# A change to a kernel

A Trainium2 kernel in raw Bass. Each change is traced through the code before it is run; then its result is given, and at the end why.

## The inputs

From the reference program:

~~~python
kernel_name = 'mk_cond_resid_d4_seqx_r8_019a22'
~~~

The reference program's inputs, by name, type and shape:

~~~text
x: float32 [32, 32, 512]
itok_B_0_15: int32 [32]
itok_Bx16_0_63: int32 [32, 16]
itok_B_207_1644: int32 [32]
itok_B_0_30: int32 [32]
itok_B_0_7: int32 [32]
L0_cond_weight: float32 [16, 512, 512]
L1_cond_Wq: float32 [4096, 512]
L1_cond_Wk: float32 [1024, 512]
L1_cond_Wv: float32 [1024, 512]
L1_cond_Wo: float32 [512, 4096]
L1_cond_q_norm_w: float32 [128]
L1_cond_k_norm_w: float32 [128]
L1_cond_k_cache: float32 [64, 32, 8, 128]
L1_cond_v_cache: float32 [64, 32, 8, 128]
L2_cond_weights: float32 [32, 32, 32]
L3_cond_W: float32 [512, 512]
L3_cond_Wr: float32 [8, 512]
L3_cond_A: float32 [8, 16, 512]
L3_cond_B: float32 [8, 512, 16]
~~~

## The kernel

This version passes the check below. Parts that the changes do not touch are left out, as marked.

~~~python
from contextlib import ExitStack
import numpy as np
import concourse.bass as bass
from concourse import mybir
F32 = mybir.dt.float32
F32R = mybir.dt.float32r
I32 = mybir.dt.int32
U32 = mybir.dt.uint32
ALU = mybir.AluOpType
ACT = mybir.ActivationFunctionType
AX_X = mybir.AxisListType.X
SP_ENGINE = mybir.EngineType.SP
P = 128
NB, SEQ, HID = 32, 32, 512
D, HQ, HK = 128, 32, 8
G = HQ // HK
PAGES, PSIZE, NPP = 64, 32, 16
L = NPP * PSIZE
KEYS = L + SEQ
NCH = L // P + 1
TB = P // SEQ
NT = NB // TB
KC = HID // P
QKV_BLOCKS = (HQ + 2 * HK) * D // HID
QK_BLOCKS = (HQ + HK) * D // HID
Q_BLOCKS = HQ * D // HID
QK_ROW = QK_BLOCKS * P
Q_COLS = Q_BLOCKS * P
SLOTS = NPP + 1
E, R = 8, 16
ER = E * R
SCALE = 1.0 / float(np.sqrt(D))
EPS = 1e-6
LANG_BIAS = 5.0
SCALING = 2.0
MASKED = -1e30
C_IDENT, C_FREQ, C_KEY, C_EXPERT, C_TOKEN = 0, P, P + D // 2, P + D // 2 + L, P + D // 2 + L + E
C_ALL = C_TOKEN + 1
TURN_A = 6.28125
TURN_B = float(np.round((2 * np.pi - TURN_A) * 2.0**21) / 2.0**21)
TURN_C = float(np.float32(2 * np.pi - TURN_A - TURN_B))
ROUND = 1.5 * 2.0**23
SIN_LIMIT = 3.1415925
def after_start(value):
    return not isinstance(value, int) or value > 0
def build(nc, x_tok, x_feat, adapter, pages, lens, subject, language, w0, wqkv, wo, kcache, vcache,
          q_w, k_w, w2, w3, a3, b3, consts, out):
    qk_dram = nc.dram_tensor("qk_scratch", (NB, D, QK_ROW), F32).ap()
    v_dram = nc.dram_tensor("v_scratch", (NB * SEQ, HK * D), F32).ap()
    o_dram = nc.dram_tensor("o_scratch", (NB, D, HQ * SEQ), F32).ap()
    x1_dram = nc.dram_tensor("x1_scratch", (NB * SEQ, HID), F32).ap()
    ctx = ExitStack()
    stage_a, stage_b, stage_c = ExitStack(), ExitStack(), ExitStack()
    with ctx:
        def sem(name):
            return ctx.enter_context(nc.semaphore(name))
        def keep(name, shape, dt=F32):
            return ctx.enter_context(nc.sbuf_tensor(name, shape, dt))
# ... lines 59 to 66 left out
        pages_all = keep("pages_all", [P, NB * NPP], I32)
# ... lines 68 to 72 left out
        def sa(name, shape, dt=F32):
            return stage_a.enter_context(nc.sbuf_tensor(name, shape, dt))
        def pa(name):
            return stage_a.enter_context(nc.psum_tensor(name, [P, HID], F32))
# ... lines 77 to 79 left out
        x1 = sa("x1", [P, 2, HID])
        w_raw = sa("w_raw", [P, 2, KC * HID])
# ... lines 82 to 84 left out
        staged = sa("staged", [P, 2, HID])
# ... lines 86 to 103 left out
        x1t_ps, _ = pa("x1t_ps"), pa("unused_ps")
        proj_ps = [pa(f"proj_ps{i}") for i in range(2)]
        stage_a.close()
        def sb(name, shape, dt=F32):
            return stage_b.enter_context(nc.sbuf_tensor(name, shape, dt))
        kt = sb("kt", [P, 2, SLOTS, HK * PSIZE])
        vt = sb("vt", [P, 2, NCH, HK * D])
        q_raw = sb("q_raw", [P, 2, Q_COLS])
# ... lines 112 to 122 left out
        s_ps = stage_b.enter_context(nc.psum_tensor("s_ps", [P, 2 * HID], F32))
        pt_ps = [stage_b.enter_context(nc.psum_tensor(f"pt_ps{i}", [P, 2 * HID], F32)) for i in range(2)]
        o_ps = [stage_b.enter_context(nc.psum_tensor(f"o_ps{i}", [P, HID], F32)) for i in range(2)]
        stage_b.close()
        SPLIT = (SLOTS + 1) // 2 * PSIZE
        scores_ps = s_ps[:, HID - SPLIT:HID - SPLIT + KEYS]
        def sc(name, shape, dt=F32):
            return stage_c.enter_context(nc.sbuf_tensor(name, shape, dt))
# ... lines 131 to 153 left out
        acc = [stage_c.enter_context(nc.psum_tensor(f"acc{i}", [P, HID], F32)) for i in range(NT)]
        stage_c.close()
        def gated_ps(t):
            return acc[NT - 2 + t // 4][:, t % 4 * P:(t % 4 + 1) * P]
        s_const = sem("s_const")
        s_l0in = [sem(f"s_l0in{i}") for i in range(2)]
        s_x1out = sem("s_x1out")
        s_wraw = [sem(f"s_wraw{i}") for i in range(2)]
        s_stored = [sem(f"s_stored{i}") for i in range(2)]
        s_vstored = [sem(f"s_vstored{i}") for i in range(2)]
        s_index = sem("s_index")
        s_table = sem("s_table")
        s_angle = sem("s_angle")
        s_trig = sem("s_trig")
        s_l0 = sem("s_l0")
        s_x1 = sem("s_x1")
        s_x1turn = sem("s_x1turn")
        s_x1hi = sem("s_x1hi")
        s_x1lo = sem("s_x1lo")
        s_whi = sem("s_whi")
        s_wlo = sem("s_wlo")
        s_proj = sem("s_proj")
        s_square = sem("s_square")
        s_cross = sem("s_cross")
# ... lines 178 to 182 left out
        s_staged = sem("s_staged")
        s_blank = sem("s_blank")
        s_q = [sem(f"s_q{i}") for i in range(2)]
        s_k = [sem(f"s_k{i}") for i in range(2)]
# ... lines 187 to 225 left out
        N_CONST = 8
        QK_UNITS, UNITS = QK_BLOCKS * NT, QKV_BLOCKS * NT
        BODY = 2 * NT
        PAIRS, TP = NB * HK, TB * HK
        K_DMAS = NPP + 1
        Q_SPLITS = (3, 4)
        HEADS = 2 * G
        def last_sequence(t, n):
            return isinstance(t, int) and TB * t + n // HK + 1 >= NB
        block = ctx.enter_context(nc.Block())
        @block.sync
        def _(sp):
# ... lines 238 to 240 left out
            sp.dma_start(lens_all[:, :], lens.partition_broadcast(P)).then_inc(s_const, 16)
            sp.dma_start(pages_all[:, :], pages.partition_broadcast(P)).then_inc(s_const, 16)
            sp.dma_start(lang_all[:, :], language.partition_broadcast(P)).then_inc(s_const, 16)
            sp.dma_start(qk_w[:, 0, :], q_w.partition_broadcast(P)).then_inc(s_const, 16)
            sp.dma_start(qk_w[:, 1, :], k_w.partition_broadcast(P)).then_inc(s_const, 16)
            sp.wait_ge(s_const, 16 * N_CONST)
            for t in range(NT):
                c = t % 2
                if t >= 2:
                    sp.wait_ge(s_l0, t - 1)
                    sp.wait_ge(s_x1, t - 1)
                sp.dma_start(x0t[:, c], x_feat[:, :, t * P:(t + 1) * P]).then_inc(s_l0in[c], 16)
                sp.dma_start(x0[:, c], x_tok[t * P:(t + 1) * P, :]).then_inc(s_l0in[c], 16)
                for b in range(TB):
                    a = sp.value_load(adapter_sb[0:1, TB * t + b:TB * t + b + 1], min_val=0,
                                      max_val=w0.shape[0] - 1)
                    sp.dma_start(w0_sb[:, c, b], w0[bass.ds(a, 1)].rearrange("o p c n -> (o p) c n"))\
                      .then_inc(s_l0in[c], 16)
                if t < 2:
                    sp.dma_start(w_raw[:, t], wqkv[t]).then_inc(s_wraw[t], 16)
                if t >= 1:
                    sp.wait_ge(s_x1, t)
                    sp.dma_start(x1_dram[(t - 1) * P:t * P, :], x1[:, (t - 1) % 2]).then_inc(s_x1out, 16)
            sp.wait_ge(s_x1, NT)
            sp.dma_start(x1_dram[(NT - 1) * P:NT * P, :], x1[:, (NT - 1) % 2]).then_inc(s_x1out, 16)
            def load_w(j, c):
                sp.wait_ge(s_wlo, j - 1)
                sp.dma_start(w_raw[:, c:c + 1], wqkv[bass.ds(j, 1)].rearrange("o p n -> p o n"))\
                  .then_inc(s_wraw[c], 16)
            def load_new(b, c):
                qk = qk_dram[bass.ds(b, 1)].rearrange("o d n -> (o d) n")
                sp.dma_start(q_raw[:, c], qk[:, 0:Q_COLS]).then_inc(s_q[c], 16)
                sp.dma_start(kt[:, c, NPP], qk[:, Q_COLS:]).then_inc(s_k[c], 16)
            def load_pages(b, c, with_new=False):
                _, page = nc.values_load_multi_w_load_instructions(
                    pages_all[0:1, bass.ds(b * NPP, NPP)], engines=[SP_ENGINE], min_val=0,
                    max_val=PAGES - 1)
                if with_new:
                    load_new(b, c)
                for j in range(NPP):
                    sp.dma_start(kt[:, c, j], kcache[bass.ds(page[j], 1)].rearrange("o d n -> (o d) n"))\
                      .then_inc(s_k[c], 16)
            load_w(2, 0)
            sp.wait_ge(s_l0, NT)
            load_pages(0, 0)
            load_pages(1, 1)
            def units(i):
                for n in range(BODY):
                    t, c = n % NT, n % 2
                    sp.wait_ge(s_staged, BODY * i + n + 1)
                    dst = qk_dram[TB * t:TB * t + TB, :, bass.ds((2 * i + n // NT) * P, P)]
                    sp.dma_start(dst.rearrange("b d n -> d b n"),
                                 staged[:, c].rearrange("d (b n) -> d b n", b=TB))\
                      .then_inc(s_stored[c], 16)
                    if n == 1:
                        load_w(2 * i + 3, 1)
                    if n == NT + 1 and not (isinstance(i, int) and 2 * i + 4 >= QKV_BLOCKS):
                        load_w(2 * i + 4, 0)
            with sp.Fori(0, QK_BLOCKS // 2 - 1) as i:
                units(i)
            units(QK_BLOCKS // 2 - 1)
            def load_new_v(b, c):
                sp.dma_start(vt[0:SEQ, c, NCH - 1], v_dram[bass.ds(b * SEQ, SEQ), :]).then_inc(s_vnew[c], 16)
            for u in range(QK_UNITS, UNITS):
                t, h, c = u % NT, u // NT - QK_BLOCKS, u % 2
                sp.wait_ge(s_square, u + 1)
                sp.dma_start(v_dram[t * P:(t + 1) * P, h * HID:(h + 1) * HID], square[:, c])\
                  .then_inc(s_vstored[c], 16)
                if u == QK_UNITS + 4:
                    for c in range(2):
                        sp.wait_ge(s_stored[c], 16 * QK_UNITS // 2)
                    sp.wait_ge(s_wlo, QKV_BLOCKS)
                    load_new(0, 0)
                    load_new(1, 1)
            for c in range(2):
                sp.wait_ge(s_vstored[c], 16 * (UNITS - QK_UNITS) // 2)
            load_new_v(0, 0)
            load_new_v(1, 1)
            def store_o(b, c):
                sp.wait_ge(s_o, HK * (b + 1))
                sp.dma_start(o_dram[bass.ds(b, 1)].rearrange("o d n -> (o d) n"),
                             o_sb[:, c].rearrange("d k n -> d (k n)")).then_inc(s_ostored[c], 16)
            def tile(t):
                for m in range(TB):
                    b, c = TB * t + m, m % 2
                    if isinstance(t, int) and b < 2:
                        continue
                    sp.wait_ge(s_klo, HK * (b - 1))
                    load_pages(b, c, with_new=True)
                    store_o(b - 2, c)
                    sp.wait_ge(s_pv, HK * (b - 1))
                    load_new_v(b, c)
# ... lines 333 to 335 left out
            def load_wo(k, c):
                sp.dma_start(wo_raw[c][:, :, :], wo[:, bass.ds(k * G, G), :]).then_inc(s_oin[c], 16)
            def load_heads(k, c):
                sp.dma_start(o_raw[c][:, :, :], o_dram[:, :, bass.ds(k * P, P)].rearrange("b d n -> d b n"))\
                  .then_inc(s_oin[c], 16)
# ... lines 341 to 343 left out
            load_wo(0, 0)
            for half in range(2):
                ks = slice(half * HK // 2, (half + 1) * HK // 2)
                sp.wait_ge(s_o, HK * (NB - 1) + ks.stop)
                sp.dma_start(o_dram[NB - 1, :, ks.start * P:ks.stop * P],
                             o_sb[:, 1, ks].rearrange("d k n -> d (k n)")).then_inc(s_ostored[1], 16)
                if half == 0:
                    sp.wait_ge(s_ostored[0], 16 * NB // 2)
                    sp.wait_ge(s_ostored[1], 16 * NB // 2)
                    load_heads(0, 0)
            sp.wait_ge(s_ostored[1], 16 * (NB // 2 + 1))
            load_wo(1, 1)
            load_heads(1, 1)
            sp.dma_start(w3_sb[:, :, :], w3).then_inc(s_late, 16)
            sp.dma_start(a3_sb[:, :, :], a3).then_inc(s_late, 16)
            sp.dma_start(b3_sb[:, :], b3).then_inc(s_late, 16)
            sp.wait_ge(s_x1out, 16 * NT)
            sp.dma_start(res1[:, :, :], x1_dram.rearrange("(t p) n -> p t n", p=P)).then_inc(s_late, 16)
            sp.wait_ge(s_w2blank, 1)
            for t in range(NT):
                _, subj = nc.values_load_multi_w_load_instructions(
                    subject_sb[0:1, t * TB:(t + 1) * TB], engines=[SP_ENGINE], min_val=0,
                    max_val=w2.shape[0] - 1)
                for b in range(TB):
                    q = slice(SEQ * b, SEQ * b + SEQ)
                    sp.dma_start(w2_sb[q, t, q], w2[bass.ds(subj[b], 1)].rearrange("o c d -> (o c) d"))\
                      .then_inc(s_late2, 16)
            with sp.Fori(1, HK // 2) as i:
                for c in range(2):
                    sp.wait_ge(s_olo, HEADS * (i - 1) + G * (c + 1))
# ... lines 374 to 380 left out
        def _(pool):
            pool.memset(minus_half[:, :], -0.5)
            def rows_of(b):
                pool.tensor_copy(v_now[:, :], v_rows[:, bass.ds(b * (NCH - 1), NCH - 1)])
                pool.drain()
            def gather(c, j):
                pool.indirect_dma_start(vt[:, c, j], None, vcache,
                                        bass.IndirectOffsetOnAxis(ap=v_now[:, j:j + 1], axis=0))\
                    .then_inc(s_v[c], 16)
            def units(i):
                for n in range(BODY):
                    u, c, r = BODY * i + n, n % 2, n % 4
                    pool.wait_ge(s_cross, u + 1)
                    pool.wait_ge(s_sumsq, u + 1)
                    pool.tensor_tensor(straight[:, r], straight[:, r], crossed[:, c], ALU.add)\
                        .then_inc(s_rot, 1)
                    pool.tensor_scalar(meansq[:, r], sumsq[:, r], 1.0 / D, EPS, ALU.mult, ALU.add)
                    pool.drain()
                    pool.tensor_tensor(rstd[:, r], meansq[:, r], minus_half[:, :], ALU.pow)\
                        .then_inc(s_rstd, 1)
            pool.wait_ge(s_index, 1)
            pool.wait_ge(s_x1lo, NT)
            pool.wait_ge(s_x1out, 16 * NT)
            for c in range(2):
                if c == 1:
                    pool.wait_ge(s_v[0], 16 * (NCH - 1))
                rows_of(c)
                for j in range(NCH - 1):
                    gather(c, j)
            with pool.Fori(0, QK_BLOCKS // 2) as i:
                units(i)
            def tile(t):
                for n in range(TP):
                    p, r = TP * t + n, n % 4
                    m = n // HK + 1
                    j = n % HK - (HK - NCH + 1)
                    fetch = not (isinstance(t, int) and TB * t + m in (1, NB))
                    if fetch and j == -1:
                        pool.wait_ge(s_v[(m + 1) % 2], 16 * (NCH - 1) * (2 * t + (m + 1) // 2))
                    if fetch and j == 0:
                        pool.wait_ge(s_pv, HK * (TB * t + m - 1))
                    pool.wait_ge(s_inv, p + 1)
                    pool.tensor_tensor(probs[:, r, 0:KEYS], probs[:, r, 0:KEYS],
                                       inverse[:, r:r + 1].to_broadcast([P, KEYS]), ALU.mult)\
                        .then_inc(s_norm, 1)
                    if fetch and j == -1:
                        rows_of(TB * t + m)
                    if fetch and j >= 0:
                        gather(m % 2, j)
            tile(0)
            with pool.Fori(1, NT - 1) as t:
                tile(t)
            tile(NT - 1)
        @block.scalar
        def _(act):
            act.wait_ge(s_angle, 1)
            act.activation(straight[:, 0], reduced[0], ACT.Sin).then_inc(s_trig, 1)
            act.activation(straight[:, 1], reduced[1], ACT.Sin).then_inc(s_trig, 1)
            act.activation(straight[:, 2], reduced[1], ACT.Sin, scale=-1.0).then_inc(s_trig, 1)
            def split_w(j, c, landed):
                act.wait_ge(s_wraw[c], 16 * landed)
                if after_start(NT * (j - 1)):
                    act.wait_ge(s_proj, NT * (j - 1))
                act.activation(w_hi[:, c], w_raw[:, c], ACT.Copy).then_inc(s_whi, 1)
            for t in range(NT):
                act.wait_ge(s_x1turn, t + 1)
                act.activation(x1t_hi[:, :, t * P:(t + 1) * P],
                               x1t_ps[:, :].rearrange("p (c n) -> p c n", c=KC), ACT.Copy)\
                   .then_inc(s_x1hi, 1)
                if t == 0:
                    split_w(0, 0, 1)
            def scale(u, n):
                act.wait_ge(s_rstd, u + 1)
                if after_start(u - 1):
                    act.wait_ge(s_turned, u - 1)
                for g in range(G):
                    last = act.activation(rotated[:, n % 2, g * D:(g + 1) * D],
                                          straight[:, n % 4, g * D:(g + 1) * D], ACT.Copy,
                                          scale=rstd[:, n % 4, g:g + 1])
                last.then_inc(s_scaled, 1)
            def stage(u, n, rounds):
                if after_start(rounds):
                    act.wait_ge(s_stored[n % 2], 16 * rounds)
                act.wait_ge(s_turned, u + 1)
                act.activation(staged[:, n % 2].rearrange("d (b g s) -> d g b s", b=TB, g=G),
                               turn_ps[n % 2][:, :].rearrange("d (g b s) -> d g b s", b=TB, g=G),
                               ACT.Copy).then_inc(s_staged, 1)
            def units(i):
                first, last = isinstance(i, int) and i == 0, isinstance(i, int) and i == QK_BLOCKS // 2
                for n in range(BODY):
                    u = BODY * i + n
                    if n == 2:
                        split_w(2 * i + 1, 1, i + 1)
                    if n == NT + 2 and not last:
                        split_w(2 * i + 2, 0, i + 2)
                    if last and n < 4:
                        if n < 2:
                            scale(u - 2, n - 2)
                        for m in ((n,), (n,), (2, 3), ())[n]:
                            stage(BODY * i + m - 4, m - 4, NT * i + (m - 4) // 2)
                    act.wait_ge(s_proj, u + 1)
                    if last:
                        if n >= 2:
                            act.wait_ge(s_vstored[n % 2], 16 * (n // 2))
                        else:
                            act.wait_ge(s_sumsq, u - 1)
                        act.activation(square[:, n % 2], proj_ps[n % 2][:, :], ACT.Copy)\
                           .then_inc(s_square, 1)
                    else:
                        if after_start(u - 1):
                            act.wait_ge(s_sumsq, u - 1)
                        act.activation(square[:, n % 2], proj_ps[n % 2][:, :], ACT.Square)\
                           .then_inc(s_square, 1)
                    if not (first and n < 2) and not last:
                        scale(u - 2, n - 2)
                    if not (first and n < 4) and not last:
                        stage(u - 4, n - 4, NT * i + (n - 4) // 2)
# ... lines 498 to 501 left out
            def split_k(t, n):
                hk, c, r = n % HK, n // HK % 2, n % 4
                p = TP * t + n
                if hk == 0:
                    act.wait_ge(s_k[c], 16 * K_DMAS * (2 * t + n // HK // 2 + 1))
                if after_start(p - 3):
                    act.wait_ge(s_scores, p - 3)
                act.activation(k_hi[:, r].rearrange("d (a b) -> d a b", b=PSIZE),
                               kt[:, c, :, hk * PSIZE:(hk + 1) * PSIZE], ACT.Copy).then_inc(s_khi, 1)
            def split_q(t, m, h):
                c, cols = m % 2, slice(h * Q_COLS // 2, (h + 1) * Q_COLS // 2)
                if h == 0:
                    act.wait_ge(s_q[c], 16 * (2 * t + m // 2 + 1))
                    if after_start(TB * t + m - 1):
                        act.wait_ge(s_scores, HK * (TB * t + m - 1))
                act.activation(q_hi[:, c, cols], q_raw[:, c, cols], ACT.Copy).then_inc(s_qhi, 1)
            def slot(t, n, do_exp, do_split):
                p = TP * t + n
                if not (isinstance(p, int) and p < 2):
                    act.wait_ge(s_pt, p - 1)
                    if after_start(p - 3):
                        act.wait_ge(s_pv, p - 3)
                    act.activation(probs_t[:, n % 2], pt_ps[n % 2][:, 0:NCH * P], ACT.Copy)\
                       .then_inc(s_ptc, 1)
                if do_split:
                    split_k(t, n + 2)
                if n % HK in Q_SPLITS and not last_sequence(t, n):
                    split_q(t, n // HK + 1, n % HK - Q_SPLITS[0])
                if do_exp:
                    act.wait_ge(s_low, p + 1)
                    act.activation(probs[:, n % 4, 0:KEYS], probs[:, n % 4, 0:KEYS], ACT.Exp,
                                   bias=low[:, n % 4:n % 4 + 1], scale=-1.0,
                                   accum_out=total[:, n % 4:n % 4 + 1]).then_inc(s_exp, 1)
# ... lines 535 to 538 left out
            for c in range(2):
                act.wait_ge(s_vstored[c], 16 * (UNITS - QK_UNITS) // 2)
            for n in range(TP):
                slot(0, n, True, True)
# ... lines 543 to 547 left out
            def head(i, n):
                c, g, h = n // G, n % G, HEADS * i + n
                if g == 0:
                    act.wait_ge(s_oin[c], 32 * (i + 1))
                if after_start(h - 1):
                    act.wait_ge(s_wo, h - 1)
                act.activation(o_hi[:, n % 2].rearrange("d (b s) -> d b s", s=SEQ),
                               o_raw[c][:, :, g * SEQ:(g + 1) * SEQ], ACT.Copy)
                act.activation(wo_hi[:, n % 2], wo_raw[c][:, g], ACT.Copy).then_inc(s_ohi, 1)
# ... lines 557 to 568 left out
        def _(pe):
            pe.wait_ge(s_const, 16 * N_CONST)
            def turn_x1(t):
                pe.wait_ge(s_x1, t + 1)
                if t >= 1:
                    pe.wait_ge(s_x1lo, t)
                for k in range(KC):
                    last = pe.transpose(x1t_ps[:, k * P:(k + 1) * P], x1[:, t % 2, k * P:(k + 1) * P],
                                        ident)
                last.then_inc(s_x1turn, 1)
            for t in range(NT):
                c = t % 2
                pe.wait_ge(s_l0in[c], 16 * (TB + 2) * (t // 2 + 1))
                if t >= 2:
                    pe.wait_ge(s_x1, t - 1)
                for k in range(KC):
                    for b in range(TB):
                        last = pe.matmul(l0_ps[c][SEQ * b:SEQ * b + SEQ, :],
                                         x0t[:, c, k, SEQ * b:SEQ * b + SEQ], w0_sb[:, c, b, k, :],
                                         start=(k == 0), stop=(k == KC - 1))
                last.then_inc(s_l0, 1)
                if t >= 1:
                    turn_x1(t - 1)
            turn_x1(NT - 1)
            pe.wait_ge(s_x1lo, NT)
            def project(u, n):
                t, c = n % NT, n // NT
                for k in range(KC):
                    xs, ws = slice(t * P, (t + 1) * P), slice(k * HID, (k + 1) * HID)
                    for a, w in ((x1t_hi, w_hi), (x1t_hi, w_lo), (x1t_lo, w_hi)):
                        last = pe.matmul(proj_ps[n % 2][:, :], a[:, k, xs], w[:, c, ws],
                                         start=(k == 0 and w is w_hi and a is x1t_hi),
                                         stop=(k == KC - 1 and a is x1t_lo))
                last.then_inc(s_proj, 1)
            def turn(u, n):
                pe.wait_ge(s_scaled, u + 1)
                if after_start(u - 1):
                    pe.wait_ge(s_staged, u - 1)
                for g in range(G):
                    last = pe.transpose(turn_ps[n % 2][:, g * P:(g + 1) * P],
                                        rotated[:, n % 2, g * D:(g + 1) * D], ident)
                last.then_inc(s_turned, 1)
            def units(i):
                first, last = isinstance(i, int) and i == 0, isinstance(i, int) and i == QK_BLOCKS // 2
                for n in range(BODY):
                    u = BODY * i + n
                    if n % NT == 0:
                        pe.wait_ge(s_wlo, 2 * i + n // NT + 1)
                    if after_start(u - 1):
                        if last and n >= 2:
                            pe.wait_ge(s_square, u - 1)
                        else:
                            pe.wait_ge(s_cross, u - 1)
                    project(u, n)
                    if not (first and n < 3) and not (last and n >= 3):
                        turn(u - 3, n - 3)
            units(0)
            with pe.Fori(1, QK_BLOCKS // 2) as i:
                units(i)
            units(QK_BLOCKS // 2)
            def scores(t, n):
                p, hk, c, r = TP * t + n, n % HK, n // HK % 2, n % 4
                if hk == 0:
                    pe.wait_ge(s_qlo, 2 * (TB * t + n // HK + 1))
                pe.wait_ge(s_klo, p + 1)
                if after_start(p):
                    pe.wait_ge(s_low, p)
                for lo, hi in ((0, SPLIT), (SPLIT, KEYS)):
                    for q, k in ((q_hi, k_hi), (q_hi, k_lo), (q_lo, k_hi)):
                        last = pe.matmul(scores_ps[:, lo:hi], q[:, c, hk * P:(hk + 1) * P],
                                         k[:, r, lo:hi], start=(q is q_hi and k is k_hi),
                                         stop=(q is q_lo))
                last.then_inc(s_scores, 1)
            def turn_probs(p, n):
                pe.wait_ge(s_norm, p + 1)
                if after_start(p - 1):
                    pe.wait_ge(s_ptc, p - 1)
                for j in range(NCH):
                    last = pe.transpose(pt_ps[n % 2][:, j * P:(j + 1) * P],
                                        probs[:, n % 4, j * P:(j + 1) * P], ident)
                last.then_inc(s_pt, 1)
# ... lines 650 to 662 left out
            def slot(t, n, do_scores, do_turn, do_values):
                p = TP * t + n
                if do_scores:
                    scores(t, n)
                if do_turn:
                    turn_probs(p - 2, n - 2)
                if do_values:
                    values(p - 3, (n - 3) % TP, 2 * t + (n - 3) // (2 * HK) + 1)
# ... lines 671 to 676 left out
            for n in range(3):
                slot(NT, n, False, n < 2, True)
            def head(i, n, first, last_head):
                pe.wait_ge(s_olo, HEADS * i + n + 1)
                for t in range(NT):
                    for a, w in ((o_hi, wo_hi), (o_hi, wo_lo), (o_lo, wo_hi)):
                        last = pe.matmul(acc[t][:, :], a[:, n % 2, t * P:(t + 1) * P], w[:, n % 2],
                                         start=(first and a is o_hi and w is wo_hi),
                                         stop=(last_head and a is o_lo))
                    if last_head:
                        last.then_inc(s_acc, 1)
                if not last_head:
                    last.then_inc(s_wo, 1)
# ... lines 690 to 714 left out
            def base(t):
                for k in range(KC):
                    pe.matmul(acc[t][:, :], r3t[:, t, k], w3_sb[:, k], start=(k == 0), stop=False)
# ... lines 718 to 732 left out
        def _(dve):
# ... lines 734 to 769 left out
            H = D // 2
            for w in range(2):
                for half in range(2):
                    here, other = (qk_w[:, w, x * H:(x + 1) * H].unsqueeze(1).to_broadcast([P, NT, H])
                                   for x in (half, 1 - half))
                    cosine, sine = (straight[:, x].rearrange("p (t f) -> p t f", f=H)
                                    for x in (0, 1 if half else 2))
                    dve.tensor_tensor(table[:, 2 * w, :, half * H:(half + 1) * H], cosine, here, ALU.mult)
                    last = dve.tensor_tensor(table[:, 2 * w + 1, :, half * H:(half + 1) * H], sine, other,
                                             ALU.mult)
            last.then_inc(s_table, 1)
            dve.wait_ge(s_table, 1)
            def split_w(j, c):
                dve.wait_ge(s_whi, j + 1)
                dve.tensor_tensor(w_lo[:, c], w_raw[:, c], w_hi[:, c].bitcast(F32), ALU.subtract)\
                   .then_inc(s_wlo, 1)
            for t in range(NT):
                c = t % 2
                dve.wait_ge(s_l0, t + 1)
                if t >= 2:
                    dve.wait_ge(s_x1out, 16 * (t - 1))
                    dve.wait_ge(s_x1turn, t - 1)
                dve.tensor_tensor(x1[:, c], l0_ps[c][:, :], x0[:, c], ALU.add).then_inc(s_x1, 1)
                dve.wait_ge(s_x1hi, t + 1)
                xs = slice(t * P, (t + 1) * P)
                dve.tensor_tensor(x1t_lo[:, :, xs], x1t_ps[:, :].rearrange("p (c n) -> p c n", c=KC),
                                  x1t_hi[:, :, xs].bitcast(F32), ALU.subtract).then_inc(s_x1lo, 1)
                if t == 0:
                    split_w(0, 0)
            def units(i, w):
                for n in range(BODY):
                    u, t = BODY * i + n, n % NT
                    if n == 4:
                        split_w(2 * i + 1, 1)
                    if n == NT + 4:
                        split_w(2 * i + 2, 0)
                    both = proj_ps[n % 2][:, :].rearrange("p (g h f) -> p g h f", g=G, h=2)
                    dve.wait_ge(s_square, u + 1)
                    if after_start(u - 3):
                        dve.wait_ge(s_scaled, u - 3)
                    dve.tensor_tensor(straight[:, n % 4].rearrange("p (g d) -> p g d", g=G),
                                      proj_ps[n % 2][:, :].rearrange("p (g d) -> p g d", g=G),
                                      table[:, 2 * w, t:t + 1, :].to_broadcast([P, G, D]), ALU.mult)
                    if after_start(u - 1):
                        dve.wait_ge(s_rot, u - 1)
                    swapped = crossed[:, n % 2].rearrange("p (g h f) -> p g h f", g=G, h=2)
                    for half in range(2):
                        last = dve.tensor_tensor(
                            swapped[:, :, half, :], both[:, :, 1 - half, :],
                            table[:, 2 * w + 1, t:t + 1, half * H:(half + 1) * H].to_broadcast([P, G, H]),
                            ALU.mult)
                    last.then_inc(s_cross, 1)
                    dve.tensor_reduce(sumsq[:, n % 4], square[:, n % 2].rearrange("p (g d) -> p g d", g=G),
                                      AX_X, ALU.add).then_inc(s_sumsq, 1)
            units(0, 0)
            with dve.Fori(1, Q_BLOCKS // 2) as i:
                units(i, 0)
            units(Q_BLOCKS // 2, 1)
            dve.wait_ge(s_proj, QK_UNITS + 4)
            split_w(QKV_BLOCKS - 1, 1)
            for c in range(2):
                dve.wait_ge(s_stored[c], 16 * QK_UNITS // 2)
                dve.wait_ge(s_vstored[c], 16 * (UNITS - QK_UNITS) // 2)
            dve.wait_ge(s_x1out, 16 * NT)
            dve.memset(vt[SEQ:2 * SEQ, :, NCH - 1], 0.0)
            dve.memset(vt[2 * SEQ:P, :, NCH - 1], 0.0)
            dve.memset(probs[:, :, KEYS:], 0.0)
            dve.memset(mask[:, :, L:], 0.0)
            dve.drain()
            dve.memset(low[:, :], 0.0).then_inc(s_blank, 1)
            dve.drain()
            def write_mask(b, c):
                dve.tensor_scalar(mask[:, c, 0:L], key_no, lens_f[:, bass.ds(b, 1)], MASKED, ALU.is_ge,
                                  ALU.mult)
                dve.drain()
            def split_k(t, n):
                hk, c, r = n % HK, n // HK % 2, n % 4
                dve.wait_ge(s_khi, TP * t + n + 1)
                dve.tensor_tensor(k_lo[:, r].rearrange("d (a b) -> d a b", b=PSIZE),
                                  kt[:, c, :, hk * PSIZE:(hk + 1) * PSIZE],
                                  k_hi[:, r].bitcast(F32).rearrange("d (a b) -> d a b", b=PSIZE),
                                  ALU.subtract).then_inc(s_klo, 1)
            def split_q(t, m, h):
                c, cols = m % 2, slice(h * Q_COLS // 2, (h + 1) * Q_COLS // 2)
                dve.wait_ge(s_qhi, 2 * (TB * t + m) + h + 1)
                dve.tensor_tensor(q_lo[:, c, cols], q_raw[:, c, cols], q_hi[:, c, cols].bitcast(F32),
                                  ALU.subtract).then_inc(s_qlo, 1)
            def slot(t, n, do_pair, do_inverse, do_split, do_o):
                p = TP * t + n
                if do_inverse:
                    dve.wait_ge(s_exp, p)
                if do_pair:
                    dve.wait_ge(s_scores, p + 1)
                if do_inverse:
                    dve.reciprocal(inverse[:, (n - 1) % 4:(n - 1) % 4 + 1],
                                   total[:, (n - 1) % 4:(n - 1) % 4 + 1]).then_inc(s_inv, 1)
                if do_pair:
                    dve.tensor_tensor_reduce(probs[:, n % 4, 0:KEYS], scores_ps, mask[:, n // HK % 2],
                                             -SCALE, 3e38, ALU.add, ALU.min, low[:, n % 4:n % 4 + 1])\
                       .then_inc(s_low, 1)
                if do_split:
                    split_k(t, n + 2)
                if n % HK in Q_SPLITS and not last_sequence(t, n):
                    split_q(t, n // HK + 1, n % HK - Q_SPLITS[0])
                if n % HK == Q_SPLITS[1] + 1 and not last_sequence(t, n):
                    write_mask(TB * t + n // HK + 1, (n // HK + 1) % 2)
                if do_o:
                    k = (n - 3) % TP
                    b, hk = k // HK, k % HK
                    done = 2 * t + (n - 3) // (2 * HK)
                    dve.wait_ge(s_pv, p - 2)
                    if hk == 0 and after_start(done):
                        dve.wait_ge(s_ostored[b % 2], 16 * done)
                    dve.tensor_copy(o_sb[:, b % 2, hk], o_ps[(n - 3) % 2][:, 0:P]).then_inc(s_o, 1)
            write_mask(0, 0)
            for h in range(2):
                split_q(0, 0, h)
            split_k(0, 0)
            split_k(0, 1)
            for n in range(TP):
                slot(0, n, True, n >= 1, True, n >= 3)
            with dve.Fori(1, NT - 1) as t:
                for n in range(TP):
                    slot(t, n, True, True, True, True)
            for n in range(TP + 3):
                slot(NT - 1, n, n < TP, n < TP + 1, n < TP - 2, True)
            dve.memset(w2_sb[:, :], 0.0).then_inc(s_w2blank, 1)
            def head(i, n):
                c, g, h = n // G, n % G, HEADS * i + n
                dve.wait_ge(s_ohi, h + 1)
                dve.tensor_tensor(o_lo[:, n % 2].rearrange("d (b s) -> d b s", s=SEQ),
                                  o_raw[c][:, :, g * SEQ:(g + 1) * SEQ],
                                  o_hi[:, n % 2].bitcast(F32).rearrange("d (b s) -> d b s", s=SEQ),
                                  ALU.subtract)
                dve.tensor_tensor(wo_lo[:, n % 2], wo_raw[c][:, g], wo_hi[:, n % 2].bitcast(F32),
                                  ALU.subtract).then_inc(s_olo, 1)
# ... lines 906 to 961 left out
def kernel(**inputs):
    import concourse.bacc as bacc
    from concourse.bass_utils import run_bass_kernel_spmd
    def arr(name):
        return np.asarray(inputs[name])
    def feature_chunks(w):
        return w.T.reshape(KC, P, -1).transpose(1, 0, 2)
# ... lines 969 to 1001 left out
    aps = {k: nc.dram_tensor(k, v.shape, mybir.dt.from_np(v.dtype), kind="ExternalInput").ap()
           for k, v in arrays.items()}
    out = nc.dram_tensor("out", (NB * SEQ, HID), F32, kind="ExternalOutput").ap()
# ... lines 1005 to 1008 left out
~~~

## The check

Each version is built for the chip and then run in the instruction-level simulator with its race detector on. The run must end, and the outputs must be finite and agree with the reference within bounds. A version can fail by a data race, a semaphore race, a deadlock, NaN or inf, wrong values, a read of memory that it has not written, or a refusal by the build. The simulator fills memory that was never written with NaN and refuses most reads of bytes that still belong to an earlier tile. The race detector takes semaphore waits and drains, with what follows from them, as order. Queue order serves between TensorE's matmuls and transposes, except in the row-tile case below; on another engine it does not order a compute instruction's write after an earlier compute instruction's read, whatever the distance. It also counts as data races, when nothing orders them, two engines on one PSUM bank and 32-partition quadrant, reads included; two matmuls from different row tiles of one tiling mode into one bank and quadrant; and two Pool instructions in which different Q7 cores both read or both write the same 16 partitions, the cores being counted from each operand's start partition. A wait on an engine's compute instruction covers its earlier compute instructions. Most reads of SBUF or PSUM bytes last written under another tensor's name are refused, padding included.

## Change 1, to the kernel above

~~~diff
--- before.py
+++ after.py
@@ -43,6 +43,8 @@
 SIN_LIMIT = 3.1415925
 def after_start(value):
     return not isinstance(value, int) or value > 0
+def place(i, n):
+    return (n // 2, n % 2) if isinstance(i, int) and i == 0 else (n % NT, n // NT)
 def build(nc, x_tok, x_feat, adapter, pages, lens, subject, language, w0, wqkv, wo, kcache, vcache,
           q_w, k_w, w2, w3, a3, b3, consts, out):
     qk_dram = nc.dram_tensor("qk_scratch", (NB, D, QK_ROW), F32).ap()
@@ -157,7 +159,7 @@
             return acc[NT - 2 + t // 4][:, t % 4 * P:(t % 4 + 1) * P]
         s_const = sem("s_const")
         s_l0in = [sem(f"s_l0in{i}") for i in range(2)]
-        s_x1out = sem("s_x1out")
+        s_x1out = [sem(f"s_x1out{i}") for i in range(2)]
         s_wraw = [sem(f"s_wraw{i}") for i in range(2)]
         s_stored = [sem(f"s_stored{i}") for i in range(2)]
         s_vstored = [sem(f"s_vstored{i}") for i in range(2)]
@@ -244,8 +246,36 @@
             sp.dma_start(qk_w[:, 0, :], q_w.partition_broadcast(P)).then_inc(s_const, 16)
             sp.dma_start(qk_w[:, 1, :], k_w.partition_broadcast(P)).then_inc(s_const, 16)
             sp.wait_ge(s_const, 16 * N_CONST)
+            def load_w(j, c):
+                if not isinstance(j, int) or j >= 2:
+                    sp.wait_ge(s_wlo, j - 1)
+                sp.dma_start(w_raw[:, c:c + 1], wqkv[bass.ds(j, 1)].rearrange("o p n -> p o n"))\
+                  .then_inc(s_wraw[c], 16)
+            def load_pages(b, c, with_new=False):
+                _, page = nc.values_load_multi_w_load_instructions(
+                    pages_all[0:1, bass.ds(b * NPP, NPP)], engines=[SP_ENGINE], min_val=0,
+                    max_val=PAGES - 1)
+                if with_new:
+                    load_new(b, c)
+                for j in range(NPP):
+                    sp.dma_start(kt[:, c, j], kcache[bass.ds(page[j], 1)].rearrange("o d n -> (o d) n"))\
+                      .then_inc(s_k[c], 16)
+            def load_new(b, c):
+                qk = qk_dram[bass.ds(b, 1)].rearrange("o d n -> (o d) n")
+                sp.dma_start(q_raw[:, c], qk[:, 0:Q_COLS]).then_inc(s_q[c], 16)
+                sp.dma_start(kt[:, c, NPP], qk[:, Q_COLS:]).then_inc(s_k[c], 16)
+            def store(i, n):
+                (t, half), c = place(i, n), n % 2
+                sp.wait_ge(s_staged, BODY * i + n + 1)
+                dst = qk_dram[TB * t:TB * t + TB, :, bass.ds((2 * i + half) * P, P)]
+                sp.dma_start(dst.rearrange("b d n -> d b n"),
+                             staged[:, c].rearrange("d (b n) -> d b n", b=TB))\
+                  .then_inc(s_stored[c], 16)
+            LAG = 10
             for t in range(NT):
                 c = t % 2
+                for n in range(max(2 * t - LAG, 0), max(2 * t + 2 - LAG, 0)):
+                    store(0, n)
                 if t >= 2:
                     sp.wait_ge(s_l0, t - 1)
                     sp.wait_ge(s_x1, t - 1)
@@ -256,49 +286,34 @@
                                       max_val=w0.shape[0] - 1)
                     sp.dma_start(w0_sb[:, c, b], w0[bass.ds(a, 1)].rearrange("o p c n -> (o p) c n"))\
                       .then_inc(s_l0in[c], 16)
-                if t < 2:
-                    sp.dma_start(w_raw[:, t], wqkv[t]).then_inc(s_wraw[t], 16)
+                if t == 0:
+                    load_w(0, 0)
+                    load_w(1, 1)
                 if t >= 1:
                     sp.wait_ge(s_x1, t)
-                    sp.dma_start(x1_dram[(t - 1) * P:t * P, :], x1[:, (t - 1) % 2]).then_inc(s_x1out, 16)
+                    sp.dma_start(x1_dram[(t - 1) * P:t * P, :], x1[:, (t - 1) % 2])\
+                      .then_inc(s_x1out[(t - 1) % 2], 16)
+            load_w(2, 0)
+            load_w(3, 1)
             sp.wait_ge(s_x1, NT)
-            sp.dma_start(x1_dram[(NT - 1) * P:NT * P, :], x1[:, (NT - 1) % 2]).then_inc(s_x1out, 16)
-            def load_w(j, c):
-                sp.wait_ge(s_wlo, j - 1)
-                sp.dma_start(w_raw[:, c:c + 1], wqkv[bass.ds(j, 1)].rearrange("o p n -> p o n"))\
-                  .then_inc(s_wraw[c], 16)
-            def load_new(b, c):
-                qk = qk_dram[bass.ds(b, 1)].rearrange("o d n -> (o d) n")
-                sp.dma_start(q_raw[:, c], qk[:, 0:Q_COLS]).then_inc(s_q[c], 16)
-                sp.dma_start(kt[:, c, NPP], qk[:, Q_COLS:]).then_inc(s_k[c], 16)
-            def load_pages(b, c, with_new=False):
-                _, page = nc.values_load_multi_w_load_instructions(
-                    pages_all[0:1, bass.ds(b * NPP, NPP)], engines=[SP_ENGINE], min_val=0,
-                    max_val=PAGES - 1)
-                if with_new:
-                    load_new(b, c)
-                for j in range(NPP):
-                    sp.dma_start(kt[:, c, j], kcache[bass.ds(page[j], 1)].rearrange("o d n -> (o d) n"))\
-                      .then_inc(s_k[c], 16)
-            load_w(2, 0)
-            sp.wait_ge(s_l0, NT)
-            load_pages(0, 0)
-            load_pages(1, 1)
+            sp.dma_start(x1_dram[(NT - 1) * P:NT * P, :], x1[:, (NT - 1) % 2])\
+              .then_inc(s_x1out[(NT - 1) % 2], 16)
+            for n in range(2 * NT - LAG, 2 * NT):
+                store(0, n)
+                if n == 2 * NT - LAG:
+                    sp.wait_ge(s_l0, NT)
+                    load_pages(0, 0)
+                if n == 2 * NT - LAG + 2:
+                    load_pages(1, 1)
             def units(i):
                 for n in range(BODY):
-                    t, c = n % NT, n % 2
-                    sp.wait_ge(s_staged, BODY * i + n + 1)
-                    dst = qk_dram[TB * t:TB * t + TB, :, bass.ds((2 * i + n // NT) * P, P)]
-                    sp.dma_start(dst.rearrange("b d n -> d b n"),
-                                 staged[:, c].rearrange("d (b n) -> d b n", b=TB))\
-                      .then_inc(s_stored[c], 16)
+                    store(i, n)
                     if n == 1:
+                        load_w(2 * i + 2, 0)
+                    if n == NT + 1:
                         load_w(2 * i + 3, 1)
-                    if n == NT + 1 and not (isinstance(i, int) and 2 * i + 4 >= QKV_BLOCKS):
-                        load_w(2 * i + 4, 0)
-            with sp.Fori(0, QK_BLOCKS // 2 - 1) as i:
+            with sp.Fori(1, QK_BLOCKS // 2) as i:
                 units(i)
-            units(QK_BLOCKS // 2 - 1)
             def load_new_v(b, c):
                 sp.dma_start(vt[0:SEQ, c, NCH - 1], v_dram[bass.ds(b * SEQ, SEQ), :]).then_inc(s_vnew[c], 16)
             for u in range(QK_UNITS, UNITS):
@@ -357,7 +372,8 @@
             sp.dma_start(w3_sb[:, :, :], w3).then_inc(s_late, 16)
             sp.dma_start(a3_sb[:, :, :], a3).then_inc(s_late, 16)
             sp.dma_start(b3_sb[:, :], b3).then_inc(s_late, 16)
-            sp.wait_ge(s_x1out, 16 * NT)
+            for c in range(2):
+                sp.wait_ge(s_x1out[c], 16 * NT // 2)
             sp.dma_start(res1[:, :, :], x1_dram.rearrange("(t p) n -> p t n", p=P)).then_inc(s_late, 16)
             sp.wait_ge(s_w2blank, 1)
             for t in range(NT):
@@ -398,16 +414,19 @@
                     pool.drain()
                     pool.tensor_tensor(rstd[:, r], meansq[:, r], minus_half[:, :], ALU.pow)\
                         .then_inc(s_rstd, 1)
+            units(0)
             pool.wait_ge(s_index, 1)
             pool.wait_ge(s_x1lo, NT)
-            pool.wait_ge(s_x1out, 16 * NT)
+            for c in range(2):
+                pool.wait_ge(s_x1out[c], 16 * NT // 2)
             for c in range(2):
                 if c == 1:
                     pool.wait_ge(s_v[0], 16 * (NCH - 1))
                 rows_of(c)
                 for j in range(NCH - 1):
                     gather(c, j)
-            with pool.Fori(0, QK_BLOCKS // 2) as i:
+                units(c + 1)
+            with pool.Fori(3, QK_BLOCKS // 2) as i:
                 units(i)
             def tile(t):
                 for n in range(TP):
@@ -439,16 +458,14 @@
             act.activation(straight[:, 2], reduced[1], ACT.Sin, scale=-1.0).then_inc(s_trig, 1)
             def split_w(j, c, landed):
                 act.wait_ge(s_wraw[c], 16 * landed)
-                if after_start(NT * (j - 1)):
-                    act.wait_ge(s_proj, NT * (j - 1))
+                if not isinstance(j, int) or j >= 2:
+                    act.wait_ge(s_proj, 2 * NT - 1 if isinstance(j, int) and j == 2 else NT * (j - 1))
                 act.activation(w_hi[:, c], w_raw[:, c], ACT.Copy).then_inc(s_whi, 1)
-            for t in range(NT):
+            def high_part(t):
                 act.wait_ge(s_x1turn, t + 1)
                 act.activation(x1t_hi[:, :, t * P:(t + 1) * P],
                                x1t_ps[:, :].rearrange("p (c n) -> p c n", c=KC), ACT.Copy)\
                    .then_inc(s_x1hi, 1)
-                if t == 0:
-                    split_w(0, 0, 1)
             def scale(u, n):
                 act.wait_ge(s_rstd, u + 1)
                 if after_start(u - 1):
@@ -469,9 +486,13 @@
                 first, last = isinstance(i, int) and i == 0, isinstance(i, int) and i == QK_BLOCKS // 2
                 for n in range(BODY):
                     u = BODY * i + n
-                    if n == 2:
+                    if first and n == 0:
+                        split_w(0, 0, 1)
+                    if first and n % 2 == 0:
+                        high_part(n // 2)
+                    if n == 0 if first else n == 2:
                         split_w(2 * i + 1, 1, i + 1)
-                    if n == NT + 2 and not last:
+                    if (n == BODY - 1 if first else n == NT + 2) and not last:
                         split_w(2 * i + 2, 0, i + 2)
                     if last and n < 4:
                         if n < 2:
@@ -576,7 +597,7 @@
                     last = pe.transpose(x1t_ps[:, k * P:(k + 1) * P], x1[:, t % 2, k * P:(k + 1) * P],
                                         ident)
                 last.then_inc(s_x1turn, 1)
-            for t in range(NT):
+            def layer_0(t):
                 c = t % 2
                 pe.wait_ge(s_l0in[c], 16 * (TB + 2) * (t // 2 + 1))
                 if t >= 2:
@@ -587,12 +608,9 @@
                                          x0t[:, c, k, SEQ * b:SEQ * b + SEQ], w0_sb[:, c, b, k, :],
                                          start=(k == 0), stop=(k == KC - 1))
                 last.then_inc(s_l0, 1)
-                if t >= 1:
-                    turn_x1(t - 1)
-            turn_x1(NT - 1)
-            pe.wait_ge(s_x1lo, NT)
-            def project(u, n):
-                t, c = n % NT, n // NT
+                turn_x1(t)
+            def project(i, n):
+                t, c = place(i, n)
                 for k in range(KC):
                     xs, ws = slice(t * P, (t + 1) * P), slice(k * HID, (k + 1) * HID)
                     for a, w in ((x1t_hi, w_hi), (x1t_hi, w_lo), (x1t_lo, w_hi)):
@@ -612,14 +630,17 @@
                 first, last = isinstance(i, int) and i == 0, isinstance(i, int) and i == QK_BLOCKS // 2
                 for n in range(BODY):
                     u = BODY * i + n
-                    if n % NT == 0:
-                        pe.wait_ge(s_wlo, 2 * i + n // NT + 1)
+                    if first and n % 2 == 0:
+                        layer_0(n // 2)
+                        pe.wait_ge(s_x1lo, n // 2 + 1)
+                    if n < 2 if first else n % NT == 0:
+                        pe.wait_ge(s_wlo, 2 * i + place(i, n)[1] + 1)
                     if after_start(u - 1):
                         if last and n >= 2:
                             pe.wait_ge(s_square, u - 1)
                         else:
                             pe.wait_ge(s_cross, u - 1)
-                    project(u, n)
+                    project(i, n)
                     if not (first and n < 3) and not (last and n >= 3):
                         turn(u - 3, n - 3)
             units(0)
@@ -783,25 +804,28 @@
                 dve.wait_ge(s_whi, j + 1)
                 dve.tensor_tensor(w_lo[:, c], w_raw[:, c], w_hi[:, c].bitcast(F32), ALU.subtract)\
                    .then_inc(s_wlo, 1)
-            for t in range(NT):
+            def layer_0(t):
                 c = t % 2
                 dve.wait_ge(s_l0, t + 1)
                 if t >= 2:
-                    dve.wait_ge(s_x1out, 16 * (t - 1))
+                    dve.wait_ge(s_x1out[c], 16 * (t // 2))
                     dve.wait_ge(s_x1turn, t - 1)
                 dve.tensor_tensor(x1[:, c], l0_ps[c][:, :], x0[:, c], ALU.add).then_inc(s_x1, 1)
+                if t == 0:
+                    split_w(0, 0)
                 dve.wait_ge(s_x1hi, t + 1)
                 xs = slice(t * P, (t + 1) * P)
                 dve.tensor_tensor(x1t_lo[:, :, xs], x1t_ps[:, :].rearrange("p (c n) -> p c n", c=KC),
                                   x1t_hi[:, :, xs].bitcast(F32), ALU.subtract).then_inc(s_x1lo, 1)
-                if t == 0:
-                    split_w(0, 0)
             def units(i, w):
                 for n in range(BODY):
-                    u, t = BODY * i + n, n % NT
-                    if n == 4:
+                    first = isinstance(i, int) and i == 0
+                    u, t = BODY * i + n, place(i, n)[0]
+                    if first and n % 2 == 0:
+                        layer_0(n // 2)
+                    if n == 0 if first else n == 4:
                         split_w(2 * i + 1, 1)
-                    if n == NT + 4:
+                    if n == BODY - 1 if first else n == NT + 4:
                         split_w(2 * i + 2, 0)
                     both = proj_ps[n % 2][:, :].rearrange("p (g h f) -> p g h f", g=G, h=2)
                     dve.wait_ge(s_square, u + 1)
@@ -829,8 +853,8 @@
             split_w(QKV_BLOCKS - 1, 1)
             for c in range(2):
                 dve.wait_ge(s_stored[c], 16 * QK_UNITS // 2)
-                dve.wait_ge(s_vstored[c], 16 * (UNITS - QK_UNITS) // 2)
-            dve.wait_ge(s_x1out, 16 * NT)
+            for c in range(2):
+                dve.wait_ge(s_x1out[c], 16 * NT // 2)
             dve.memset(vt[SEQ:2 * SEQ, :, NCH - 1], 0.0)
             dve.memset(vt[2 * SEQ:P, :, NCH - 1], 0.0)
             dve.memset(probs[:, :, KEYS:], 0.0)
@@ -886,6 +910,8 @@
                 split_q(0, 0, h)
             split_k(0, 0)
             split_k(0, 1)
+            for c in range(2):
+                dve.wait_ge(s_vstored[c], 16 * (UNITS - QK_UNITS) // 2)
             for n in range(TP):
                 slot(0, n, True, n >= 1, True, n >= 3)
             with dve.Fori(1, NT - 1) as t:
~~~

### Trace

1. Hunks, in the diff's order.
   - `place(i, n)`: with int i = 0 it gives (n // 2, n % 2), otherwise (n % NT, n // NT).
   - `s_x1out` becomes two semaphores.
   - SP: `load_w`, `load_pages` and `load_new` move up. `store(i, n)` is new, with `LAG = 10`, touching `staged`, `qk_dram` and `s_stored`. Stores of i = 0 are spread over the t loop and a tail loop. `load_w(2, 0)` and `load_w(3, 1)` precede `sp.wait_ge(s_x1, NT)`. The Fori runs over 1..4.
   - Pool: `units(0)` comes before the gathers, units(1) and units(2) between them, then Fori(3, 5).
   - Act: `high_part` moves into units(0), and the `split_w` places change.
   - PE: `layer_0` and `turn_x1` move into units(0), and `project` takes (i, n).
   - DVE: `layer_0` moves into units(0), `s_x1out` is waited per parity, and the `s_vstored` wait moves after the first splits.

2. Constants: NT = 8, BODY = 16, QKV_BLOCKS = 12, QK_BLOCKS = 10, TB = 4. For i = 0, unit n handles token tile n // 2 and weight half n % 2, so layer_0(t) runs at n = 2t on PE and DVE, and high_part(t) at n = 2t on Act.

3. Weights. Are halves overwritten early?
   - Half 0 is last read in i = 0 by unit 14. Act's `split_w(2, 0, 2)` at n = 15 waits `s_proj` >= 2 * NT - 1 = 15, which covers units 0..14.
   - DVE writes `w_lo[:, 0]` after `s_whi` >= 3, which follows that wait.
   - Half 1 is rewritten at i = 1, n = 2 after `s_proj` >= 8 * 2 = 16, past unit 15.
   - `w_raw` loads are 0, 1, 2, 3, then 4..11 for i = 1..4. `s_wraw` counts i + 1 and i + 2 match, and `load_w(j)` waits `s_wlo` >= j - 1, the split of j - 2.

4. `s_x1out` parity. DVE layer_0(2) waits `s_x1out[0]` >= 16 (store of tile 0), layer_0(3) waits `s_x1out[1]` >= 16 (tile 1), and layer_0(7) waits `s_x1out[1]` >= 48 (tiles 1, 3, 5). Each total names one fixed set of stores, so no later DMA can fill the count.

5. Where do SP's stores fall? `range(max(2 * t - LAG, 0), max(2 * t + 2 - LAG, 0))` is empty for t = 0..4. It gives 0, 1 at t = 5; 2, 3 at t = 6; 4, 5 at t = 7. The tail `range(2 * NT - LAG, 2 * NT)` gives 6..15. All sixteen are stored once. The tail comes after `sp.wait_ge(s_x1, NT)`, which asks for 8.

6. Can the staging ring stall on those stores? Act runs `stage(u - 4, n - 4, NT * i + (n - 4) // 2)` at n >= 4, and its first wait is `act.wait_ge(s_stored[n % 2], 16 * rounds)`.
   - At n = 4 and 5 rounds is 0, so there is no wait.
   - At n = 6, stage(2) needs `s_stored[0]` >= 16, which is store 0 at SP t = 5. SP gets there once its t = 4 trip passes `s_x1` >= 4.
   - That increment is DVE's layer_0(3) at n = 6, which needs DVE n = 5, fed by `s_square` >= 6 from Act n = 5. Store 0 itself needs `s_staged` >= 1 from Act n = 4. No circle here.

7. Middle trips.
   - Act n = 8, stage(4), needs `s_stored[0]` >= 32, store 2 at SP t = 6, past `s_x1` >= 5. That is DVE layer_0(4) at n = 8, needing `s_square` >= 8 from Act n = 7. It moves.
   - Act n = 10, stage(6), needs store 4 at SP t = 7, past `s_x1` >= 6, from DVE n = 10, needing `s_square` >= 10 from Act n = 9. It moves.
   - PE keeps pace: at n = 9, turn(6) asks `s_scaled` >= 7 and `s_staged` >= 5, both given by Act n = 8.

8. Last trip of the pattern. Act n = 12 raises `s_square` to 13, runs scale(10), then calls stage(8) with rounds = 8 // 2 = 4, so it waits `s_stored[0]` >= 64.
   - Even stores before the tail are 0, 2 and 4, which make 48. The missing 16 come from store(0, 6), first in the tail.
   - SP after t = 7: its `sp.wait_ge(s_x1, t)` for 7 is met by DVE layer_0(6) at n = 12. `load_w(2, 0)` and `load_w(3, 1)` need `s_wlo` >= 1 and 2, given at DVE n = 0. Then SP stands at `s_x1` >= 8.

9. Who raises `s_x1` to 8? Only DVE's `dve.tensor_tensor(x1[:, c], l0_ps[c][:, :], x0[:, c], ALU.add)` in layer_0(7), reached at DVE n = 14.
   - Before that DVE must finish n = 13, whose `dve.wait_ge(s_square, u + 1)` asks for 14.
   - The 14th increment is Act's square at n = 13, which follows stage(8) of n = 12 in Act's own stream. Act is parked there on `s_stored[0]` >= 64.
   - The circle is therefore: Act n = 12 waits for store 6; SP waits for `s_x1` = 8 before store 6; DVE waits for `s_square` = 14 before that add; Act must leave n = 12 to give it.

10. Does another line break the circle? The increments of `s_stored[0]` come only from `store`, and `s_x1` only from layer_0. The waits sit in each engine's own stream and block it in order. Lines 498 to 501 of Act are left out, but the same values arise whatever form i = 0 takes, since rounds depends only on NT * 0 + 4. No timing avoids it.

11. Remaining places.
   - Pool's units(0) needs `s_cross` and `s_sumsq` only. Its `minus_half` memset precedes a `pool.drain()` before the pow.
   - `load_pages(0, 0)` still follows `s_x1` and `s_l0` at NT.
   - The gathers still follow `s_x1lo` at NT and both `s_x1out` totals of 64.
   - DVE's `s_vstored` wait now comes before the first slot, ahead of its first write to `probs` there. The aliasing of stage_b with `square` rests on omitted allocations.

12. Weighing: the four-way wait is met on every schedule in the first body of units, before any later overlap could matter. The forecast is a hang, with Act at stage(8), SP at `s_x1` >= 8, DVE at `s_square` >= 14, and PE and Pool starved behind them.

Verdict before the run: it deadlocks (chance of passing: 3 in 100).

### Result

The version deadlocked.

~~~text
DeadlockException: Deadlock detected!
simulate(): machine quiescent with 13 timeline(s) still parked — deadlock:
  Core 0: SP waits for DVE, DVE waits for ACT, ACT waits for SP.
  The program has branches, so an instruction said to be still to come may never run.
  Core 0: SP is stuck at I-570 (DMACopy, kernel.py:299): s_x1 (Sem116) is 7 and must be >= 8. DVE I-9334 (TensorTensor, kernel.py:813) would add 1, but comes 6 instructions after I-9325, where DVE is stuck.
  Core 0: DVE is stuck at I-9325 (EventSemaphore, just before kernel.py:834): s_square (Sem123) is 13 and must be >= 14. ACT I-4386 (Activation, kernel.py:513) would add 1, but comes 3 instructions after I-4382, where ACT is stuck; 34 more instructions would add to it.
  Core 0: ACT is stuck at I-4382 (EventSemaphore, just before kernel.py:482): s_stored0 (Sem107) is 48 and must be >= 64. SP I-572 (DMACopy, kernel.py:271) would add 16, but comes 1 instruction after I-570, where SP is stuck; 12 more instructions would add to it.
  Core 0: PE is stuck at I-6146 (Matmult, kernel.py:626): s_staged (Sem130) is 8 and must be >= 9. ACT I-4383 (Activation, kernel.py:482) would add 1, but comes 1 instruction after I-4382, where ACT is stuck; 23 mor
~~~

## Trying a fix

Steps 8 and 9 found it: SP holds store 6 behind `s_x1` 7 of 8, ACT needs `s_stored0` 64 but has 48, DVE needs `s_square` 14 but has 13. Store 6 must precede SP's last `s_x1` wait; `LAG` places it.

~~~diff
--- before.py
+++ after.py
@@ -272,5 +272,5 @@
                              staged[:, c].rearrange("d (b n) -> d b n", b=TB))\
                   .then_inc(s_stored[c], 16)
-            LAG = 10
+            LAG = 8
             for t in range(NT):
                 c = t % 2
~~~

Stores 0 to 7 now fall in trips 4 to 7 and the tail takes 8 to 15. Stores 6 and 7 need `s_staged` 7 and 8, from ACT at n = 10 and 11, which use only tiles up to 5, already loaded. ACT then reaches n = 13 and DVE layer_0(7). The remaining risk is a hidden race: the moved `s_vstored` wait of DVE depends on left-out allocations. Chance of passing: 82 in 100.

The patched version passed the check.

The run confirms that the cycle is gone and that no second fault shows; the patched version was not run on a chip. It cures the fault: store 6 leaves in trip 7, before the last `s_x1` wait. It gives up some lag: tile 7's loads now queue behind stores 6 and 7, and the two page loads behind stores 8 and 10. By the ranges, `LAG = 9` would also place store 6 in trip 7; no run tried it.

## Why change 1 failed

Each stream blocks at its wait, so an increment queued behind a wait cannot help to meet it; this follows from the code. In the first kernel all of layer 0 preceded `units`, so no `s_x1` wait depended on staging. The Trainium skill's "Debugging Trainium Hangs" page lists an unsatisfiable set of semaphore waits as a hang cause, so a chip would hang too (not run).

The trace in hindsight. The forecast of a hang was right, and steps 8 and 9 decided it. One count was wrong: step 12 calls it a "four-way wait", but step 9's circle and the message hold three engines, SP, DVE and ACT.

Steps 6 and 7 recount correctly: stages 2, 4 and 6 need 16, 32 and 48, met by stores 0, 2 and 4. Step 10 argued past Act's left-out lines 498 to 501, and the message confirms the values it assumed. Step 1 misplaces one Pool body: `units(c + 1)` follows the gathers of each `c`, so only units(1) lies between the gathers and units(2) comes after them all. The forecast does not rest on that. Step 11 left the sharing of `square`'s bytes with the later stage open, since the allocations are not printed. The patched version keeps the moved `s_vstored` wait and passed, which settles that doubt for the check.

To carry over. When a producer phase is merged into the loop that consumes it, and a store queue runs a fixed lag behind, count for every trip, the last ones and the tail included, which stores are issued before each blocking wait on the storing engine. Then check that the producer can reach that wait's value without the stores queued behind it.
